# A change to a kernel

A Trainium2 kernel in raw Bass. Each change is traced through the code before it is run; then its result is given, and at the end why.

## The inputs

From the reference program:

~~~python
kernel_name = 'mk_seq_preln_d1_jaxref_r8_e99c20'
~~~

The reference program's inputs, by name, type and shape:

~~~text
L0_attn_hidden_size: float32 [2, 1024, 512]
L0_attn_Wq_c: float32 [192, 512]
L0_attn_bq_c: float32 [192]
L0_attn_Wq_up: float32 [6144, 192]
L0_attn_bq_up: float32 [6144]
L0_attn_Wkv_c: float32 [128, 512]
L0_attn_bkv_c: float32 [128]
L0_attn_Wkv_up: float32 [8192, 64]
L0_attn_bkv_up: float32 [8192]
L0_attn_Wo: float32 [512, 128]
L0_attn_bo: float32 [512]
L0_ffn_k0: bool [512, 512]
L0_ffn_s0: float32 []
L0_ffn_k1: bool [512, 512]
L0_ffn_s1: float32 []
L0_ffn_k2: bool [512, 512]
L0_ffn_s2: float32 []
~~~

## The kernel

This version passes the check below.

~~~python
from contextlib import ExitStack
import numpy as np
import concourse.bass as bass
from concourse import mybir
F32 = mybir.dt.float32
F32R = mybir.dt.float32r
U8 = mybir.dt.uint8
ACT = mybir.ActivationFunctionType
ALU = mybir.AluOpType
AX = mybir.AxisListType
ds = bass.ds
P = 128
NH = 32
NOPE, ROPE, VH = 128, 64, 128
QHEAD = NOPE + ROPE
QL, KVL = 192, 64
QB = QL - P
HID = 512
KT = HID // P
BATCH, SEQ = 2, 1024
TOK = BATCH * SEQ
TT = TOK // P
BLK = 512
NB = TOK // BLK
UN = BLK // P
KEYT = SEQ // P
NG = NB * NH
EPS = 1e-5
SCALE = float(1.0 / np.sqrt(QHEAD))
EXC = round(HID * 0.8)
INH = float(np.float32(-0.8 / (1.0 - 0.8)))
R_WK, R_BK, R_BQ, R_QR, R_N = 256, 320, 321, 322, 450
HG = 4
def f32(ap):
    return ap.bitcast(F32)
def prepare(nc, dram, keep):
    with ExitStack() as ctx:
        sb = lambda n, s, d=F32: ctx.enter_context(nc.sbuf_tensor(n, s, d))
        ps = lambda n: ctx.enter_context(nc.psum_tensor(n, [P, 512], F32))
        sem = lambda n: ctx.enter_context(nc.semaphore(n))
        raw = [sb(f"raw{i}", [P, HG, R_N]) for i in range(2)]
        full = sb("w_full", [P, HG, 2, P])
        high = sb("w_high", [P, HG, 2, P], F32R)
        split = [sb(f"w_split{i}", [P, HG, 3, P], F32R) for i in range(2)]
        wcA, wcB, bqk = sb("wcA", [P, NH]), sb("wcB", [P, NH]), sb("bqk", [P, NH])
        bqr = sb("bqr", [P, NH])
        x_all = sb("x_all", [P, TT, HID])
        xn = [sb(f"xn{i}", [P, HID]) for i in range(2)]
        xnT = sb("xnT", [P, KT, TOK])
        wqc, wkvc = sb("wqc", [P, KT, 2 * P]), sb("wkvc", [P, KT, P])
        pb = sb("proj_bias", [P, 3])
        st, mv = sb("st", [P, TT, 6]), sb("mv", [P, TT, 2])
        std, rstd = sb("std", [P, TT]), sb("rstd", [P, TT])
        eps, ones = sb("eps", [P, 1]), sb("ones", [P, P])
        kvf, qaf, qbf = sb("kvf", [P, BLK]), sb("qaf", [P, BLK]), sb("qbf", [P, BLK])
        psA, psB, psC = ps("psA"), ps("psB"), ps("psC")
        psT = [ps("psT0"), ps("psT1")]
        psN, psD = ps("psN"), ps("psD")
        raw_in = [sem(f"raw_in{i}") for i in range(2)]
        split_out = [sem(f"split_out{i}") for i in range(2)]
        x_in = [sem(f"x_in{i}") for i in range(NB)]
        bias_in, w_in, absorbed, emptied, split_done, const = (
            sem(n) for n in ("bias_in", "w_in", "absorbed", "emptied", "split_done", "const"))
        step, std_done, xn_ready, xn_used, xnT_ready = (
            sem(n) for n in ("step", "std_done", "xn_ready", "xn_used", "xnT_ready"))
        proj_done, proj_out, c_done, n_done, c_out = (
            sem(n) for n in ("proj_done", "proj_out", "c_done", "n_done", "c_out"))
        groups = NH // HG
        W = 66
        vA = psA[:, 0:HG * W].rearrange("p (h c) -> p h c", c=W)
        vB = psB[:, 0:HG * W].rearrange("p (h c) -> p h c", c=W)
        vC = psC[:, 0:HG * 2].rearrange("p (h c) -> p h c", c=2)
        ident = keep["ident"]
        block = ctx.enter_context(nc.Block())
        @block.gpsimd
        def _(pool):
            for free in (emptied, xnT_ready, proj_out, c_out, split_done, xn_used, *split_out):
                pool.sem_inc(free, 1)
            nc.gpsimd.memset(ident[:], 0.0).then_inc(const, 1)
            nc.gpsimd.memset(ones[:], 1.0).then_inc(const, 1)
            nc.gpsimd.memset(eps[:], EPS).then_inc(const, 1)
            pool.wait_ge(const, 3)
            nc.gpsimd.affine_select(out=ident[:], in_=ident[:], compare_op=ALU.not_equal, fill=1.0, base=0,
                                    pattern=[[-1, P]], channel_multiplier=1).then_inc(const, 1)
        @block.sync
        def _(sp):
            def load(g, i):
                sp.dma_start(raw[i][:], dram["raw"][g].rearrange("p (h c) -> p h c", h=HG)).then_inc(raw_in[i], 16)
            def store(g, i):
                sp.dma_start(dram["weff"][g].rearrange("h p c -> p h c"),
                             f32(split[i][:].rearrange("p h t c -> p h (t c)"))).then_inc(split_out[i], 16)
            load(0, 0)
            load(1, 1)
            sp.dma_start(bqr[P - ROPE:P, :], dram["bqrT"]).then_inc(bias_in, 16)
            for n in range(NB):
                sp.dma_start(x_all[:, UN * n:UN * (n + 1), :],
                             dram["x"][n * BLK:(n + 1) * BLK, :].rearrange("(t p) d -> p t d", p=P)).then_inc(x_in[n], 16)
            sp.dma_start(wqc[:], dram["wqcT"].rearrange("(k p) c -> p k c", p=P)).then_inc(w_in, 16)
            sp.dma_start(wkvc[:], dram["wkvcT"].rearrange("(k p) c -> p k c", p=P)).then_inc(w_in, 16)
            sp.dma_start(pb[:], dram["pb"]).then_inc(w_in, 16)
            with sp.Fori(0, groups // 2 - 1) as g2:
                for i in range(2):
                    sp.wait_ge(split_done, 2 * g2 + i + 2)
                    store(2 * g2 + i, i)
                    load(2 * g2 + i + 2, i)
            for i in range(2):
                sp.wait_ge(split_done, groups + i)
                store(groups - 2 + i, i)
            for i in range(2):
                sp.wait_ge(split_out[i], 16 * (groups // 2) + 1)
        @block.tensor
        def _(pe):
            mm = nc.tensor.matmul
            with pe.Fori(0, groups // 2) as g2:
                for i in range(2):
                    pe.wait_ge(raw_in[i], 16 * (g2 + 1))
                    pe.wait_ge(emptied, 2 * g2 + i + 1)
                    for h in range(HG):
                        right = raw[i][:, h, R_WK:R_WK + W]
                        mm(vA[:, h, :], raw[i][:, h, 0:P], right, start=True, stop=True)
                        mm(vB[:, h, :], raw[i][:, h, P:2 * P], right, start=True, stop=True)
                        last = mm(vC[0:KVL, h, :], raw[i][:, h, R_WK:R_BK], raw[i][:, h, R_BK:R_QR],
                                  start=True, stop=True)
                    last.then_inc(absorbed, 1)
            pe.wait_ge(const, 4)
            with pe.Fori(0, TT // 2) as t2:
                for i in range(2):
                    if i == 0:
                        pe.wait_ge(xnT_ready, 2 * t2 + 1)
                    pe.wait_ge(xn_ready, 2 * t2 + i + 1)
                    for k in range(KT):
                        last = nc.tensor.transpose(psT[i][:, k * P:(k + 1) * P], xn[i][:, k * P:(k + 1) * P], ident[:])
                    last.then_inc(xn_used, 1)
            pe.wait_ge(xnT_ready, TT + 1)
            pe.wait_ge(w_in, 48)
            with pe.Fori(0, NB) as n:
                pe.wait_ge(proj_out, 3 * n + 1)
                for out, w, c in ((psA, wkvc, 0), (psB, wqc, 0), (psC, wqc, P)):
                    for k in range(KT):
                        last = mm(out[:], w[:, k, c:c + P], xnT[:, k, ds(n * BLK, BLK)], start=(k == 0), stop=(k == KT - 1))
                    last.then_inc(proj_done, 1)
                pe.wait_ge(proj_out, 3 * n + 4)
                pe.wait_ge(c_out, 2 * n + 1)
                for u in range(UN):
                    tok = slice(u * P, (u + 1) * P)
                    out = psD[:, u * NH:(u + 1) * NH]
                    mm(out, qaf[:, tok], wcA[:], start=True, stop=False)
                    mm(out, qbf[0:QB, tok], wcB[0:QB, :], start=False, stop=False)
                    last = mm(out, ones[:], bqk[:], start=False, stop=True)
                last.then_inc(c_done, 1)
                for u in range(UN):
                    tok = slice(u * P, (u + 1) * P)
                    last = nc.tensor.transpose(psN[:, u * KVL:(u + 1) * KVL], kvf[0:KVL, tok], ident[0:KVL, 0:KVL])
                last.then_inc(n_done, 1)
        @block.scalar
        def _(act):
            with act.Fori(0, groups // 2) as g2:
                for i in range(2):
                    act.wait_ge(absorbed, 2 * g2 + i + 1)
                    act.wait_ge(split_done, 2 * g2 + i + 1)
                    heads = ds((2 * g2 + i) * HG, HG)
                    nc.scalar.activation(full[:, :, 0, 0:KVL], vA[:, :, 0:KVL], ACT.Copy, scale=SCALE)
                    nc.scalar.activation(full[:, :, 1, 0:KVL], vB[:, :, 0:KVL], ACT.Copy, scale=SCALE)
                    nc.scalar.activation(wcA[:, heads], vA[:, :, KVL], ACT.Copy, scale=SCALE)
                    nc.scalar.activation(wcB[:, heads], vB[:, :, KVL], ACT.Copy, scale=SCALE)
                    nc.scalar.activation(keep["beff"][0:KVL, heads], vC[0:KVL, :, 1], ACT.Copy,
                                         scale=SCALE).then_inc(emptied, 1)
            act.wait_ge(step, TT * 2)
            act.wait_ge(const, 3)
            nc.scalar.activation(std[:], mv[:, :, 1], ACT.Sqrt, bias=eps[:]).then_inc(std_done, 1)
            with act.Fori(0, TT // 2) as t2:
                for i in range(2):
                    act.wait_ge(xn_used, 2 * t2 + i + 2)
                    nc.scalar.activation(xnT[:, :, ds((2 * t2 + i) * P, P)],
                                         psT[i][:].rearrange("p (k c) -> p k c", k=KT), ACT.Copy).then_inc(xnT_ready, 1)
            act.wait_ge(w_in, 48)
            with act.Fori(0, NB) as n:
                act.wait_ge(c_out, 2 * n + 1)
                for j, (out, src) in enumerate(((kvf, psA), (qaf, psB), (qbf, psC))):
                    act.wait_ge(proj_done, 3 * n + j + 1)
                    nc.scalar.activation(out[:], src[:], ACT.Identity, bias=pb[:, j:j + 1]).then_inc(proj_out, 1)
        @block.vector
        def _(dve):
            v = nc.vector
            done = sem("dve_done")
            count = [0]
            def link(ins):
                count[0] += 1
                ins.then_inc(done, 1)
                dve.wait_ge(done, count[0])
            dve.wait_ge(bias_in, 16)
            link(v.tensor_scalar(keep["beff"][KVL:P, :], bqr[KVL:P, :], SCALE, None, ALU.mult))
            per = 4
            with dve.Fori(0, groups // 2) as g2:
                for i in range(2):
                    g = 2 * g2 + i
                    base = 1 + per * g
                    dve.wait_ge(split_done, g + 1)
                    heads = ds(g * HG, HG)
                    dve.wait_ge(raw_in[i], 16 * (g2 + 1))
                    v.scalar_tensor_tensor(out=bqk[:, heads], in0=raw[i][:, :, R_BK], scalar=SCALE,
                                           in1=raw[i][:, :, R_BQ], op0=ALU.mult, op1=ALU.mult)
                    v.tensor_scalar(full[:, :, :, KVL:P], raw[i][:, :, R_QR:R_N].rearrange("p h (s c) -> p h s c", s=2),
                                    SCALE, None, ALU.mult).then_inc(done, 1)
                    dve.wait_ge(emptied, g + 2)
                    dve.wait_ge(done, base + 1)
                    v.tensor_copy(high[:], full[:]).then_inc(done, 1)
                    dve.wait_ge(split_out[i], 16 * g2 + 1)
                    v.tensor_copy(split[i][:, :, 0, :], full[:, :, 0, :]).then_inc(done, 1)
                    v.tensor_copy(split[i][0:QB, :, 2, :], full[0:QB, :, 1, :]).then_inc(done, 1)
                    dve.wait_ge(done, base + 4)
                    v.tensor_tensor(split[i][:, :, 1, :], full[:, :, 0, :], f32(high[:, :, 0, :]), ALU.subtract)
                    v.tensor_tensor(split[i][QB:P, :, 2, :], full[QB:P, :, 1, :], f32(high[QB:P, :, 1, :]),
                                    ALU.subtract).then_inc(split_done, 1)
            for t in range(TT):
                if t % UN == 0:
                    dve.wait_ge(x_in[t // UN], 16)
                v.bn_stats(st[:, t, :], x_all[:, t, :]).then_inc(step, 1)
            dve.wait_ge(step, TT)
            for t in range(TT):
                v.bn_aggr(mv[:, t, :], st[:, t, :]).then_inc(step, 1)
            dve.wait_ge(std_done, 1)
            v.reciprocal(rstd[:], std[:]).then_inc(step, 1)
            dve.wait_ge(step, 2 * TT + 1)
            with dve.Fori(0, TT // 2) as t2:
                for i in range(2):
                    t = 2 * t2 + i
                    if i == 0:
                        dve.wait_ge(xn_used, 2 * t2 + 1)
                    v.tensor_scalar(xn[i][:], x_all[:, ds(t, 1), :].rearrange("p o d -> p (o d)"),
                                    mv[:, ds(t, 1), 0], rstd[:, ds(t, 1)], ALU.subtract, ALU.mult).then_inc(xn_ready, 1)
            with dve.Fori(0, NB) as n:
                tok = ds(n * BLK, BLK)
                for j, (src, rows, hi, lo) in enumerate(((kvf, P, "kvTH", "kvTL"), (qaf, P, "qaH", "qaL"), (qbf, QB, "qbH", "qbL"))):
                    dve.wait_ge(proj_out, 3 * n + j + 2)
                    v.tensor_copy(keep[hi][:, tok], src[:]).then_inc(step, 1)
                    dve.wait_ge(step, 2 * TT + 1 + 4 * n + j + 1)
                    v.tensor_tensor(keep[lo][0:rows, tok], src[0:rows, :], f32(keep[hi][0:rows, tok]), ALU.subtract)
                dve.wait_ge(c_done, n + 1)
                v.tensor_copy(keep["c_all"][:, ds(n * NH * UN, NH * UN)].rearrange("p (h u) -> p u h", h=NH),
                              psD[:, 0:UN * NH].rearrange("p (u h) -> p u h", u=UN)).then_inc(c_out, 1)
                dve.wait_ge(n_done, n + 1)
                four = psN[:, 0:UN * KVL].rearrange("p (u c) -> p u c", u=UN)
                v.tensor_copy(keep["kvn"][:, ds(UN * n, UN), 0:KVL], four).then_inc(step, 1)
                dve.wait_ge(step, 2 * TT + 1 + 4 * n + 4)
                v.tensor_tensor(keep["kvn"][:, ds(UN * n, UN), KVL:P], four, f32(keep["kvn"][:, ds(UN * n, UN), 0:KVL]),
                                ALU.subtract).then_inc(c_out, 1)
def event(g, k):
    if isinstance(g, int):
        if g == -1:
            return 1
        if g == NG or (g == NG - 1 and k > 6):
            return 9 * g + k - 3
    return 9 * g + k - 2
def bank(g, k, par):
    return event(g, k) % 2 if isinstance(g, int) else (par + k) % 2
def attention(nc, dram, keep):
    with ExitStack() as ctx:
        sb = lambda n, s, d=F32: ctx.enter_context(nc.sbuf_tensor(n, s, d))
        sem = lambda n: ctx.enter_context(nc.semaphore(n))
        weff = [sb(f"weff{i}", [P, 3, P], F32R) for i in range(2)]
        wv = [sb(f"wv{i}", [P, VH]) for i in range(2)]
        wvH = [sb(f"wvH{i}", [P, VH], F32R) for i in range(2)]
        wvHL = [sb(f"wvHL{i}", [P, VH], F32R) for i in range(2)]
        qeH = [sb(f"qeH{i}", [P, BLK], F32R) for i in range(2)]
        qeL = [sb(f"qeL{i}", [P, BLK], F32R) for i in range(2)]
        prob = [sb(f"prob{i}", [P, SEQ]) for i in range(UN)]
        PTH = [sb(f"PTH{i}", [P, KEYT, BLK], F32R) for i in range(2)]
        PTL = [sb(f"PTL{i}", [P, KEYT, BLK], F32R) for i in range(2)]
        onorm, onormH, onormLH = sb("onorm", [P, BLK]), sb("onormH", [P, BLK], F32R), sb("onormLH", [P, BLK], F32R)
        recip_row = [sb(f"recip_row{i}", [P, BLK]) for i in range(2)]
        mx, shift, rs, recip = (sb(n, [P, 2 * UN]) for n in ("mx", "shift", "rs", "recip"))
        bv, ones = sb("bv", [NH, VH]), sb("ones_row", [NH, BLK])
        unit = sb("unit_tile", [P, VH])
        S = ctx.enter_context(nc.psum_tensor("S", [P, 2, SEQ], F32))
        X = ctx.enter_context(nc.psum_tensor("X", [P, 2, BLK], F32))
        O = ctx.enter_context(nc.psum_tensor("O", [P, BLK], F32))
        V = ctx.enter_context(nc.psum_tensor("V", [P, BLK], F32))
        weff_in = [sem(f"weff_in{i}") for i in range(2)]
        wv_in = [sem(f"wv_in{i}") for i in range(2)]
        row_in = [sem(f"row_in{i}") for i in range(2)]
        names = ("bv_in", "ones_set", "scores_ready", "max_ready", "shift_ready", "probs_ready", "x_filled",
                 "high_out", "low_out", "recip_ready", "recip_out", "pv_done", "onorm_ready", "wv_done", "vsum_out",
                 "wv_split", "onorm_high", "onorm_low")
        (bv_in, ones_set, scores_ready, max_ready, shift_ready, probs_ready, x_filled, high_out, low_out,
         recip_ready, recip_out, pv_done, onorm_ready, wv_done, vsum_out,
         wv_split, onorm_high, onorm_low) = (sem(n) for n in names)
        ident = keep["ident"]
        block = ctx.enter_context(nc.Block())
        def steps(eng, body, after=2):
            for b in range(NB):
                for h in (0, 1):
                    body(b * NH + h, b, h, h)
                with eng.Fori(1, NH // 2 - 1) as pair:
                    for par in range(2):
                        body(b * NH + 2 * pair + par, b, 2 * pair + par, par)
                for h in (NH - 2, NH - 1):
                    body(b * NH + h, b, h, h % 2)
            for g in range(NG, NG + after):
                body(g, NB, g - NG, g % 2)
        def exists(g):
            return not isinstance(g, int) or 0 <= g < NG
        def turns(g, par):
            return g // 2 + 1 if isinstance(g, int) else (g - par) // 2 + 1
        @block.sync
        def _(sp):
            def load(g, weights, par):
                if not isinstance(g, int) or g >= 2:
                    sp.wait_ge(x_filled, event(g - 3, 6))
                sp.dma_start(f32(weff[par][:].rearrange("p t c -> p (t c)")), weights).then_inc(weff_in[par], 16)
            load(0, dram["weff_h"][0], 0)
            load(1, dram["weff_h"][1], 1)
            two_on = dram["weff_h"][2:NH]
            sp.dma_start(bv[:], dram["bv"]).then_inc(bv_in, 16)
            def body(g, b, h, par):
                if exists(g - 1):
                    last = 1 - par
                    sp.wait_ge(recip_ready, g)
                    with nc.allow_non_contiguous_dma(reason="512 numbers, turned from columns into a row"):
                        sp.dma_start(dram["row"][last].rearrange("(u p) -> p u", p=P),
                                     recip[:, last * UN:(last + 1) * UN]).then_inc(recip_out, 16)
                    sp.wait_ge(recip_out, 16 * g)
                    sp.dma_start(recip_row[last][:], dram["row"][last].partition_broadcast(P)).then_inc(row_in[last], 16)
                if exists(g + 2):
                    load(g + 2, two_on[h] if not isinstance(g, int) else dram["weff_h"][(h + 2) % NH], par)
            steps(sp, body, after=1)
        @block.gpsimd
        def _(pool):
            copied = sem("wv_copied")
            nc.gpsimd.memset(ones[:], 1.0).then_inc(ones_set, 1)
            nc.gpsimd.memset(unit[:], 1.0).then_inc(ones_set, 1)
            pool.wait_ge(ones_set, 2)
            def body(g, b, h, par):
                if exists(g):
                    if not isinstance(g, int) or g >= 2:
                        pool.wait_ge(wv_split, g - 1)
                    pool.dma_start(wv[par][:], dram["wv"][h]).then_inc(wv_in[par], 16)
                if exists(g - 1):
                    i = 1 - par
                    if not isinstance(g, int) or g >= 3:
                        pool.wait_ge(wv_done, g - 2)
                    pool.wait_ge(wv_in[i], 16 * turns(g - 1, i))
                    nc.gpsimd.tensor_tensor(wvH[i][:], wv[i][:], unit[:], ALU.mult).then_inc(copied, 1)
                    nc.gpsimd.tensor_tensor(wvHL[i][0:KVL, :], wv[i][0:KVL, :], unit[0:KVL, :], ALU.mult)
                    pool.wait_ge(copied, g)
                    nc.gpsimd.tensor_tensor(wvHL[i][KVL:P, :], wv[i][KVL:P, :], f32(wvH[i][KVL:P, :]),
                                            ALU.subtract).then_inc(wv_split, 1)
                if exists(g - 2):
                    pool.wait_ge(onorm_high, g - 1)
                    nc.gpsimd.tensor_tensor(onormLH[0:KVL, :], onorm[0:KVL, :], f32(onormH[0:KVL, :]),
                                            ALU.subtract).then_inc(onorm_low, 1)
            steps(pool, body)
        @block.tensor
        def _(pe):
            mm = nc.tensor.matmul
            def free_bank(g, k, par):
                if not isinstance(g, int) or event(g, k) > 2:
                    pe.wait_ge(low_out, event(g, k) - 2)
                return X[:, bank(g, k, par), :]
            def project_queries(g, par):
                out = free_bank(g, 6, par)
                nxt = g + 1
                pe.wait_ge(weff_in[1 - par], 16 * turns(nxt, 1 - par))
                b = nxt // NH if isinstance(g, int) else block_now[0]
                tok = slice(b * BLK, (b + 1) * BLK)
                w = weff[1 - par]
                mm(out, w[:, 0, :], keep["qaH"][:, tok], start=True, stop=False)
                mm(out, w[:, 0, :], keep["qaL"][:, tok], start=False, stop=False)
                mm(out, w[:, 1, :], keep["qaH"][:, tok], start=False, stop=False)
                mm(out, w[:, 2, :], keep["qbH"][:, tok], start=False, stop=False)
                mm(out, w[0:QB, 2, :], keep["qbL"][0:QB, tok], start=False, stop=True).then_inc(x_filled, 1)
            def transposes(g, par, unit, k, part):
                out = free_bank(g, k, par)
                for j in range(4):
                    last = nc.tensor.transpose(out[:, j * P:(j + 1) * P],
                                               prob[unit][:, (4 * part + j) * P:(4 * part + j + 1) * P], ident[:])
                last.then_inc(x_filled, 1)
            block_now = [0]
            project_queries(-1, 1)
            def body(g, b, h, par):
                block_now[0] = b
                on, one, two = exists(g), exists(g - 1), exists(g - 2)
                def scores(u):
                    if u == 0:
                        pe.wait_ge(low_out, event(g - 1, 6))
                    if not isinstance(g, int) or 4 * g + u >= 2:
                        pe.wait_ge(probs_ready, 4 * g + u - 1)
                    q = slice(u * P, (u + 1) * P)
                    for c in range(2):
                        keys = slice((b // 2) * SEQ + c * BLK, (b // 2) * SEQ + (c + 1) * BLK)
                        out = S[:, u % 2, c * BLK:(c + 1) * BLK]
                        mm(out, qeH[par][:, q], keep["kvTH"][:, keys], start=True, stop=False)
                        mm(out, qeH[par][:, q], keep["kvTL"][:, keys], start=False, stop=False)
                        last = mm(out, qeL[par][:, q], keep["kvTH"][:, keys], start=False, stop=True)
                    last.then_inc(scores_ready, 1)
                def pv(back, first, end):
                    batch = ((g - back) // NH if isinstance(g, int) else b) // 2
                    for n in range(first, end):
                        kt, src = n // 2, (PTH, PTL)[n % 2]
                        ins = mm(O[:], keep["kvn"][:, batch * KEYT + kt, :], src[par if back == 2 else 1 - par][:, kt, :],
                                 start=(n == 0), stop=(n == 2 * KEYT - 1))
                    if end == 2 * KEYT:
                        ins.then_inc(pv_done, 1)
                if on:
                    scores(0)
                if one:
                    pe.wait_ge(probs_ready, 4 * g - 1)
                    transposes(g, par, 2, 0, 0)
                if two:
                    pe.wait_ge(low_out, event(g - 1, 3))
                    pv(2, 8, 10)
                if one:
                    transposes(g, par, 2, 1, 1)
                if two:
                    pv(2, 10, 12)
                    pv(2, 12, 16)
                if on:
                    scores(1)
                if one:
                    pe.wait_ge(probs_ready, 4 * g)
                    transposes(g, par, 3, 2, 0)
                if one:
                    transposes(g, par, 3, 3, 1)
                if on:
                    scores(2)
                    pe.wait_ge(probs_ready, 4 * g + 1)
                    transposes(g, par, 0, 4, 0)
                if one:
                    if not isinstance(g, int) or g >= 2:
                        pe.wait_ge(onorm_ready, g - 1)
                    pe.wait_ge(low_out, event(g, 2))
                    pv(1, 0, 2)
                if on:
                    transposes(g, par, 0, 5, 1)
                if one:
                    pv(1, 2, 4)
                if two:
                    pe.wait_ge(wv_split, g - 1)
                    pe.wait_ge(onorm_high, g - 1)
                    pe.wait_ge(onorm_low, g - 1)
                    mm(V[:], wvH[par][:], onormH[:], start=False, stop=False)
                    mm(V[:], wvHL[par][:], onormLH[:], start=False, stop=isinstance(h, int) and h == 1).then_inc(wv_done, 1)
                if one:
                    pv(1, 4, 6)
                if exists(g + 1) and on:
                    project_queries(g, par)
                if on:
                    scores(3)
                    pe.wait_ge(probs_ready, 4 * g + 2)
                    transposes(g, par, 1, 7, 0)
                if one:
                    pv(1, 6, 8)
                if on:
                    transposes(g, par, 1, 8, 1)
                if isinstance(h, int) and h == 1 and on:
                    if b:
                        pe.wait_ge(vsum_out, b)
                    else:
                        pe.wait_ge(bv_in, 16)
                        pe.wait_ge(ones_set, 1)
                    mm(V[:], bv[:], ones[:], start=True, stop=False)
            steps(pe, body)
        @block.scalar
        def _(act):
            def high(g, k, par, u, part, p):
                act.wait_ge(x_filled, event(g, k))
                nc.scalar.activation(PTH[p][:, 4 * part:4 * part + 4, u * P:(u + 1) * P],
                                     X[:, bank(g, k, par), :].rearrange("p (k c) -> p k c", k=4), ACT.Copy).then_inc(high_out, 1)
            def high_q(g, h, par):
                act.wait_ge(x_filled, event(g, 6))
                nc.scalar.activation(qeH[1 - par][:], X[:, bank(g, 6, par), :], ACT.Identity,
                                     bias=keep["beff"][:, ds(h, 1)]).then_inc(high_out, 1)
            high_q(-1, 0, 1)
            def body(g, b, h, par):
                on, one = exists(g), exists(g - 1)
                def exp(u):
                    col = par * UN + u
                    act.wait_ge(shift_ready, 4 * g + u + 1)
                    nc.scalar.activation(prob[u][:], S[:, u % 2, :], ACT.Exp, bias=shift[:, col:col + 1],
                                         accum_out=rs[:, col:col + 1]).then_inc(probs_ready, 1)
                for u in range(2):
                    if u == 1 and exists(g - 2):
                        if not isinstance(g, int) or g >= 3:
                            act.wait_ge(wv_done, g - 2)
                        act.wait_ge(onorm_ready, g - 1)
                        nc.scalar.activation(onormH[:], onorm[:], ACT.Copy)
                        nc.scalar.activation(onormLH[KVL:P, :], onorm[0:KVL, :], ACT.Copy).then_inc(onorm_high, 1)
                    if one:
                        high(g, 2 * u, par, 2 + u, 0, 1 - par)
                        high(g, 2 * u + 1, par, 2 + u, 1, 1 - par)
                    if on:
                        exp(u)
                if on:
                    if not isinstance(g, int) or g >= 2:
                        act.wait_ge(pv_done, g - 1)
                    high(g, 4, par, 0, 0, par)
                    high(g, 5, par, 0, 1, par)
                    exp(2)
                    if exists(g + 1):
                        high_q(g, h + 1 if not isinstance(g, int) else (h + 1) % NH, par)
                    high(g, 7, par, 1, 0, par)
                    high(g, 8, par, 1, 1, par)
                    exp(3)
            steps(act, body)
        @block.vector
        def _(dve):
            v = nc.vector
            def low(g, k, par, u, part, p):
                dve.wait_ge(high_out, event(g, k))
                at = (slice(None), slice(4 * part, 4 * part + 4), slice(u * P, (u + 1) * P))
                v.tensor_tensor(PTL[p][at], X[:, bank(g, k, par), :].rearrange("p (k c) -> p k c", k=4), f32(PTH[p][at]),
                                ALU.subtract).then_inc(low_out, 1)
            def low_q(g, h, par):
                dve.wait_ge(high_out, event(g, 6))
                v.scalar_tensor_tensor(out=qeL[1 - par][:], in0=X[:, bank(g, 6, par), :], scalar=keep["beff"][:, ds(h, 1)],
                                       in1=f32(qeH[1 - par][:]), op0=ALU.add, op1=ALU.subtract).then_inc(low_out, 1)
            low_q(-1, 0, 1)
            def body(g, b, h, par):
                on, one, two = exists(g), exists(g - 1), exists(g - 2)
                def maximum(u):
                    col = par * UN + u
                    dve.wait_ge(scores_ready, 4 * g + u + 1)
                    v.reduce_max(mx[:, col:col + 1], S[:, u % 2, :], AX.X).then_inc(max_ready, 1)
                def negated(u):
                    col = par * UN + u
                    bias = keep["c_all"][:, ds((b * NH + h) * UN + u, 1)]
                    dve.wait_ge(max_ready, 4 * g + u + 1)
                    v.scalar_tensor_tensor(out=shift[:, col:col + 1], in0=mx[:, col:col + 1], scalar=bias, in1=bias,
                                           op0=ALU.add, op1=ALU.subtract, reverse1=True).then_inc(shift_ready, 1)
                for u in range(2):
                    if u == 1 and two:
                        dve.wait_ge(pv_done, g - 1)
                        dve.wait_ge(row_in[par], 16 * turns(g - 2, par))
                        if not isinstance(g, int) or g >= 3:
                            dve.wait_ge(wv_done, g - 2)
                        v.tensor_tensor(onorm[:], O[:], recip_row[par][:], ALU.mult).then_inc(onorm_ready, 1)
                    if on:
                        maximum(u)
                    if one:
                        low(g, 2 * u, par, 2 + u, 0, 1 - par)
                    if on:
                        negated(u)
                    if one:
                        low(g, 2 * u + 1, par, 2 + u, 1, 1 - par)
                    if u == 0 and one:
                        dve.wait_ge(probs_ready, 4 * g)
                        if not isinstance(g, int) or g >= 3:
                            dve.wait_ge(recip_out, 16 * (g - 2))
                        v.reciprocal(recip[:, (1 - par) * UN:(2 - par) * UN],
                                     rs[:, (1 - par) * UN:(2 - par) * UN]).then_inc(recip_ready, 1)
                if isinstance(h, int) and h == 1 and b:
                    dve.wait_ge(wv_done, b * NH)
                    v.tensor_copy(keep["vsum"][:, (b - 1) * BLK:b * BLK], V[:]).then_inc(vsum_out, 1)
                if on:
                    for u in (2, 3):
                        k = 4 if u == 2 else 7
                        if u == 3 and exists(g + 1):
                            low_q(g, h + 1 if not isinstance(g, int) else (h + 1) % NH, par)
                        maximum(u)
                        low(g, k, par, u - 2, 0, par)
                        negated(u)
                        low(g, k + 1, par, u - 2, 1, par)
            steps(dve, body)
def feed_forward(nc, dram, keep):
    with ExitStack() as ctx:
        sb = lambda n, s, d=F32: ctx.enter_context(nc.sbuf_tensor(n, s, d))
        ps = lambda n: ctx.enter_context(nc.psum_tensor(n, [P, 512], F32))
        sem = lambda n: ctx.enter_context(nc.semaphore(n))
        flags = sb("flags", [P, 3, KT, HID], U8)
        w = sb("ffn_w", [P, 3, KT, HID], F32R)
        wo, bo = sb("wo", [P, HID]), sb("bo", [P, HID])
        sc, sc2 = sb("sc", [P, 3]), sb("sc2", [P, 3])
        row, row2 = sb("row", [P, KT]), sb("row2", [P, KT, 2])
        eps, spare = sb("eps4", [P, 1]), sb("spare", [P, 1])
        vs = sb("vs", [P, BLK])
        x1 = sb("x1", [P, TT, HID])
        xn2, y = sb("xn2", [P, UN, HID]), sb("y", [P, UN, HID])
        st, mv, std, rstd = sb("st4", [P, UN, 6]), sb("mv4", [P, UN, 2]), sb("std4", [P, UN]), sb("rstd4", [P, UN])
        aH = [sb(f"aH{i}", [P, KT, BLK], F32R) for i in range(3)]
        aL = [sb(f"aL{i}", [P, KT, BLK], F32R) for i in range(3)]
        hf = [sb(f"hf{i}", [P, BLK]) for i in range(2)]
        L = [ps(f"L{i}") for i in range(4)]
        C = [ps(f"C{i}") for i in range(4)]
        x_in = [sem(f"x1_in{n}") for n in range(NB)]
        names = ("c_in", "s_in", "k_in", "vs_ready", "projected", "turned", "layers_done", "row_ready", "const4", "w_ready",
                 "x_bo", "summed", "stats", "std4_done", "rstd4_done", "normed", "high_in", "split_in", "relu_done",
                 "split_h", "y_done", "stored")
        (c_in, s_in, k_in, vs_ready, projected, turned, layers_done, row_ready, const, w_ready, x_bo, summed, stats, std_done,
         rstd_done, normed, high_in, split_in, relu_done, split_h, y_done, stored) = (sem(n) for n in names)
        ident = keep["ident"]
        block = ctx.enter_context(nc.Block())
        def turns(eng, head, tail):
            head(0)
            with eng.Fori(0, NB - 1) as n:
                tail(n, n + 1)
            tail(NB - 1, None)
        @block.sync
        def _(sp):
            sp.dma_start(wo[:], dram["woT"]).then_inc(c_in, 16)
            sp.dma_start(bo[:], dram["bo"].partition_broadcast(P)).then_inc(c_in, 16)
            for n in range(NB):
                sp.dma_start(x1[:, UN * n:UN * (n + 1), :],
                             dram["x"][n * BLK:(n + 1) * BLK, :].rearrange("(t p) d -> p t d", p=P)).then_inc(x_in[n], 16)
            with sp.Fori(0, NB) as n:
                sp.wait_ge(y_done, UN * n + UN + 1)
                sp.dma_start(dram["out"][ds(n * BLK, BLK), :].rearrange("(t p) d -> p t d", p=P), y[:]).then_inc(stored, 16)
            sp.wait_ge(stored, 16 * NB + 1)
        @block.gpsimd
        def _(pool):
            for free in (stored, y_done):
                pool.sem_inc(free, 1)
            nc.gpsimd.memset(row[:], 1.0).then_inc(row_ready, 1)
            nc.gpsimd.memset(eps[:], EPS).then_inc(row_ready, 1)
            pool.wait_ge(row_ready, 2)
            nc.gpsimd.affine_select(out=row[:], in_=row[:], compare_op=ALU.is_ge, fill=INH, base=EXC - 1,
                                    pattern=[[-P, KT]], channel_multiplier=-1).then_inc(row_ready, 1)
            pool.wait_ge(k_in, 48)
            nc.gpsimd.tensor_scalar(w[:, 0], flags[:, 0], 2.0, -1.0, ALU.mult, ALU.add).then_inc(w_ready, 1)
            pool.wait_ge(const, 1)
            for j in (1, 2):
                for k in range(KT):
                    last = nc.gpsimd.tensor_scalar(w[:, j, k, :], flags[:, j, k, :], row2[:, k, 0:1], row2[:, k, 1:2],
                                                   ALU.mult, ALU.add)
                last.then_inc(w_ready, 1)
        @block.tensor
        def _(pe):
            mm = nc.tensor.matmul
            pe.wait_ge(c_in, 32)
            def project(n):
                pe.wait_ge(vs_ready, n + 1)
                for t in range(UN):
                    mm(C[t][:], vs[:, t * P:(t + 1) * P], wo[:], start=True, stop=True).then_inc(projected, 1)
            def turn(n):
                pe.wait_ge(normed, UN * n + UN)
                for k in range(KT):
                    for t in range(UN):
                        last = nc.tensor.transpose(C[k][:, t * P:(t + 1) * P], xn2[:, t, k * P:(k + 1) * P], ident[:])
                    last.then_inc(turned, 1)
            def hidden(layer):
                for m in range(KT):
                    cols = slice(m * P, (m + 1) * P)
                    for k in range(KT):
                        mm(L[m][:], w[:, layer, k, cols], aH[layer][:, k, :], start=(k == 0), stop=False)
                        last = mm(L[m][:], w[:, layer, k, cols], aL[layer][:, k, :], start=False, stop=(k == KT - 1))
                    last.then_inc(layers_done, 1)
            def head(n):
                project(n)
                turn(n)
            def tail(n, nxt):
                pe.wait_ge(w_ready, 1)
                pe.wait_ge(y_done, UN * n + 1)
                pe.wait_ge(split_in, KT * n + KT)
                hidden(0)
                if nxt is not None:
                    project(nxt)
                pe.wait_ge(w_ready, 3)
                pe.wait_ge(split_h, 2 * KT * n + KT)
                hidden(1)
                if nxt is not None:
                    turn(nxt)
                pe.wait_ge(split_h, 2 * KT * n + 2 * KT)
                for t in range(UN):
                    tok = slice(t * P, (t + 1) * P)
                    for k in range(KT):
                        mm(L[t][:], aH[2][:, k, tok], w[:, 2, k, :], start=(k == 0), stop=False)
                        last = mm(L[t][:], aL[2][:, k, tok], w[:, 2, k, :], start=False, stop=(k == KT - 1))
                    last.then_inc(layers_done, 1)
            turns(pe, head, tail)
        @block.scalar
        def _(act):
            for j in range(3):
                act.dma_start(flags[:, j], dram[f"k{j}"].rearrange("(k p) n -> p k n", p=P)).then_inc(k_in, 16)
                act.dma_start(sc[:, j:j + 1], dram[f"s{j}"].partition_broadcast(P)).then_inc(s_in, 16)
            def copy_sum(n):
                nc.scalar.activation(vs[:], keep["vsum"][:, ds(n * BLK, BLK)], ACT.Copy).then_inc(vs_ready, 1)
            def deviation(n):
                act.wait_ge(stats, 2 * UN * n + 2 * UN)
                nc.scalar.activation(std[:], mv[:, :, 1], ACT.Sqrt, bias=eps[:]).then_inc(std_done, 1)
            def high(n):
                for k in range(KT):
                    act.wait_ge(turned, KT * n + k + 1)
                    nc.scalar.activation(aH[0][:, k, :], C[k][:], ACT.Copy).then_inc(high_in, 1)
            def relu(n, layer):
                for m in range(KT):
                    i = layer * KT + m
                    act.wait_ge(layers_done, 3 * KT * n + i + 1)
                    if i >= 2:
                        act.wait_ge(split_h, 2 * KT * n + i - 1)
                    nc.scalar.activation(hf[m % 2][:], L[m][:], ACT.Relu, scale=sc2[:, layer:layer + 1])
                    nc.scalar.activation(aH[layer + 1][:, m, :], L[m][:], ACT.Relu,
                                         scale=sc2[:, layer:layer + 1]).then_inc(relu_done, 1)
            def head(n):
                copy_sum(n)
                act.wait_ge(row_ready, 3)
                deviation(n)
                high(n)
                act.wait_ge(const, 1)
            def tail(n, nxt):
                if nxt is not None:
                    act.wait_ge(projected, UN * nxt)
                    copy_sum(nxt)
                relu(n, 0)
                if nxt is not None:
                    deviation(nxt)
                relu(n, 1)
                if nxt is not None:
                    high(nxt)
            turns(act, head, tail)
        @block.vector
        def _(dve):
            v = nc.vector
            dve.wait_ge(s_in, 48)
            dve.wait_ge(row_ready, 3)
            v.tensor_scalar(sc2[:], sc[:], 2.0, None, ALU.mult)
            v.tensor_scalar(row2[:, :, 0], row[:], 2.0, None, ALU.mult)
            v.tensor_scalar(row2[:, :, 1], row[:], -1.0, None, ALU.mult).then_inc(const, 1)
            dve.wait_ge(c_in, 32)
            for n in range(NB):
                dve.wait_ge(x_in[n], 16)
                for t in range(UN * n, UN * (n + 1)):
                    last = v.tensor_tensor(x1[:, t, :], x1[:, t, :], bo[:], ALU.add)
                last.then_inc(x_bo, 1)
            dve.wait_ge(x_bo, NB)
            def norm(n):
                for t in range(UN):
                    row_t = x1[:, ds(UN * n + t, 1), :].rearrange("p o d -> p (o d)")
                    dve.wait_ge(projected, UN * n + t + 1)
                    v.tensor_tensor(row_t, C[t][:], row_t, ALU.add).then_inc(summed, 1)
                dve.wait_ge(summed, UN * n + UN)
                v.memset(spare[:], 0.0)
                for t in range(UN):
                    v.bn_stats(st[:, t, :], x1[:, ds(UN * n + t, 1), :].rearrange("p o d -> p (o d)")).then_inc(stats, 1)
                dve.wait_ge(stats, 2 * UN * n + UN)
                v.memset(spare[:], 0.0)
                for t in range(UN):
                    v.bn_aggr(mv[:, t, :], st[:, t, :]).then_inc(stats, 1)
                dve.wait_ge(std_done, n + 1)
                v.reciprocal(rstd[:], std[:]).then_inc(rstd_done, 1)
                dve.wait_ge(rstd_done, n + 1)
                for t in range(UN):
                    v.tensor_scalar(xn2[:, t, :], x1[:, ds(UN * n + t, 1), :].rearrange("p o d -> p (o d)"),
                                    mv[:, t, 0:1], rstd[:, t:t + 1], ALU.subtract, ALU.mult).then_inc(normed, 1)
            def low(n):
                for k in range(KT):
                    dve.wait_ge(high_in, KT * n + k + 1)
                    v.tensor_tensor(aL[0][:, k, :], C[k][:], f32(aH[0][:, k, :]), ALU.subtract).then_inc(split_in, 1)
            def split(n, layer):
                for m in range(KT):
                    dve.wait_ge(relu_done, 2 * KT * n + layer * KT + m + 1)
                    v.tensor_tensor(aL[layer + 1][:, m, :], hf[m % 2][:], f32(aH[layer + 1][:, m, :]),
                                    ALU.subtract).then_inc(split_h, 1)
            def head(n):
                norm(n)
                low(n)
            def tail(n, nxt):
                split(n, 0)
                if nxt is not None:
                    norm(nxt)
                split(n, 1)
                if nxt is not None:
                    low(nxt)
                dve.wait_ge(stored, 16 * n + 1)
                for t in range(UN):
                    dve.wait_ge(layers_done, 3 * KT * n + 2 * KT + t + 1)
                    v.scalar_tensor_tensor(out=y[:, t, :], in0=L[t][:], scalar=sc[:, 2:3],
                                           in1=x1[:, ds(UN * n + t, 1), :].rearrange("p o d -> p (o d)"),
                                           op0=ALU.mult, op1=ALU.add).then_inc(y_done, 1)
            turns(dve, head, tail)
def layer(nc, dram):
    with ExitStack() as ctx:
        sb = lambda c, n, s, d=F32: c.enter_context(nc.sbuf_tensor(n, s, d))
        keep = {"ident": sb(ctx, "ident", [P, P]), "vsum": sb(ctx, "vsum", [P, TOK])}
        with ExitStack() as inner:
            keep |= {
                "beff": sb(inner, "beff", [P, NH]), "c_all": sb(inner, "c_all", [P, NG * UN]),
                "kvTH": sb(inner, "kvTH", [P, TOK], F32R), "kvTL": sb(inner, "kvTL", [P, TOK], F32R),
                "kvn": sb(inner, "kvn", [P, TT, P], F32R),
                "qaH": sb(inner, "qaH", [P, TOK], F32R), "qaL": sb(inner, "qaL", [P, TOK], F32R),
                "qbH": sb(inner, "qbH", [P, TOK], F32R), "qbL": sb(inner, "qbL", [P, TOK], F32R),
            }
            prepare(nc, dram, keep)
            attention(nc, dram, keep)
        feed_forward(nc, dram, keep)
def laid_out(a):
    t = lambda n: np.asarray(a["L0_attn_" + n])
    wq = t("Wq_up").reshape(NH, QHEAD, QL)
    bq = t("bq_up").reshape(NH, QHEAD)
    wkv = t("Wkv_up").reshape(NH, NOPE + VH, KVL)
    bkv = t("bkv_up").reshape(NH, NOPE + VH)
    twice = np.r_[0:P, P:QL, P:QL]
    raw = np.concatenate([wq[:, :NOPE][:, :, twice], wkv[:, :NOPE], bkv[:, :NOPE, None], bq[:, :NOPE, None],
                          wq[:, NOPE:].transpose(0, 2, 1)[:, 0:P],
                          wq[:, NOPE:].transpose(0, 2, 1)[:, np.r_[P:QL, P:QL]]], axis=2)
    wvT = wkv[:, NOPE:].transpose(0, 2, 1)
    bqc = t("bq_c")
    out = {
        "x": t("hidden_size").reshape(TOK, HID),
        "raw": raw.reshape(NH // HG, HG, P, R_N).transpose(0, 2, 1, 3).reshape(NH // HG, P, HG * R_N),
        "bqrT": bq[:, NOPE:].T,
        "wqcT": t("Wq_c").T[:, twice], "wkvcT": t("Wkv_c").T,
        "pb": np.stack([t("bkv_c"), bqc[:P], bqc[np.r_[P:QL, P:QL]]], axis=1),
        "wv": np.concatenate([wvT, wvT], axis=1), "bv": bkv[:, NOPE:],
        "woT": t("Wo").T, "bo": t("bo"),
    }
    for j in range(3):
        out[f"k{j}"] = np.asarray(a[f"L0_ffn_k{j}"])
        out[f"s{j}"] = np.asarray(a[f"L0_ffn_s{j}"]).reshape(1)
    return {n: np.ascontiguousarray(v) for n, v in out.items()}
def kernel(**inputs):
    import concourse.bacc as bacc
    from concourse.bass_utils import run_bass_kernel_spmd
    nc = bacc.Bacc("TRN2", target_bir_lowering=False, num_devices=1)
    arrays = laid_out(inputs)
    dram = {n: nc.dram_tensor("in_" + n, v.shape, mybir.dt.from_np(v.dtype), kind="ExternalInput").ap()
            for n, v in arrays.items()}
    dram["out"] = nc.dram_tensor("out", (TOK, HID), F32, kind="ExternalOutput").ap()
    dram["weff"] = nc.dram_tensor("weff_scratch", (NH // HG, HG, P, 3 * P), F32, kind="Internal").ap()
    dram["weff_h"] = dram["weff"].rearrange("g h p c -> (g h) p c")
    dram["row"] = nc.dram_tensor("row_scratch", (2, BLK), F32, kind="Internal").ap()
    layer(nc, dram)
    r = run_bass_kernel_spmd(nc, [{"in_" + n: v for n, v in arrays.items()}], core_ids=[0])
    return r.results[0]["out"].reshape(BATCH, SEQ, HID)
~~~

## The check

Each version is built for the chip and then run in the instruction-level simulator with its race detector on. The run must end, and the outputs must be finite and agree with the reference within bounds. A version can fail by a data race, a semaphore race, a deadlock, NaN or inf, wrong values, a read of memory that it has not written, or a refusal by the build. The simulator fills memory that was never written with NaN and refuses most reads of bytes that still belong to an earlier tile. The race detector takes semaphore waits and drains, with what follows from them, as order. Queue order serves between TensorE's matmuls and transposes, except in the row-tile case below; on another engine it does not order a compute instruction's write after an earlier compute instruction's read, whatever the distance. It also counts as data races, when nothing orders them, two engines on one PSUM bank and 32-partition quadrant, reads included; two matmuls from different row tiles of one tiling mode into one bank and quadrant; and two Pool instructions in which different Q7 cores both read or both write the same 16 partitions, the cores being counted from each operand's start partition. A wait on an engine's compute instruction covers its earlier compute instructions. Most reads of SBUF or PSUM bytes last written under another tensor's name are refused, padding included.

## Change 1, to the kernel above

~~~diff
--- before.py
+++ after.py
@@ -346,7 +346,7 @@
                     nc.gpsimd.tensor_tensor(wvHL[i][KVL:P, :], wv[i][KVL:P, :], f32(wvH[i][KVL:P, :]),
                                             ALU.subtract).then_inc(wv_split, 1)
                 if exists(g - 2):
-                    pool.wait_ge(onorm_high, g - 1)
+                    pool.wait_ge(onorm_high, 2 * g - 3)
                     nc.gpsimd.tensor_tensor(onormLH[0:KVL, :], onorm[0:KVL, :], f32(onormH[0:KVL, :]),
                                             ALU.subtract).then_inc(onorm_low, 1)
             steps(pool, body)
@@ -434,16 +434,16 @@
                     transposes(g, par, 0, 5, 1)
                 if one:
                     pv(1, 2, 4)
-                if two:
-                    pe.wait_ge(wv_split, g - 1)
-                    pe.wait_ge(onorm_high, g - 1)
-                    pe.wait_ge(onorm_low, g - 1)
-                    mm(V[:], wvH[par][:], onormH[:], start=False, stop=False)
-                    mm(V[:], wvHL[par][:], onormLH[:], start=False, stop=isinstance(h, int) and h == 1).then_inc(wv_done, 1)
                 if one:
                     pv(1, 4, 6)
                 if exists(g + 1) and on:
                     project_queries(g, par)
+                if two:
+                    pe.wait_ge(wv_split, g - 1)
+                    pe.wait_ge(onorm_high, 2 * g - 2)
+                    pe.wait_ge(onorm_low, g - 1)
+                    mm(V[:], wvH[par][:], onormH[:], start=False, stop=False)
+                    mm(V[:], wvHL[par][:], onormLH[:], start=False, stop=isinstance(h, int) and h == 1).then_inc(wv_done, 1)
                 if on:
                     scores(3)
                     pe.wait_ge(probs_ready, 4 * g + 2)
@@ -479,15 +479,14 @@
                     nc.scalar.activation(prob[u][:], S[:, u % 2, :], ACT.Exp, bias=shift[:, col:col + 1],
                                          accum_out=rs[:, col:col + 1]).then_inc(probs_ready, 1)
                 for u in range(2):
+                    if one:
+                        high(g, 2 * u, par, 2 + u, 0, 1 - par)
+                        high(g, 2 * u + 1, par, 2 + u, 1, 1 - par)
                     if u == 1 and exists(g - 2):
                         if not isinstance(g, int) or g >= 3:
                             act.wait_ge(wv_done, g - 2)
                         act.wait_ge(onorm_ready, g - 1)
-                        nc.scalar.activation(onormH[:], onorm[:], ACT.Copy)
-                        nc.scalar.activation(onormLH[KVL:P, :], onorm[0:KVL, :], ACT.Copy).then_inc(onorm_high, 1)
-                    if one:
-                        high(g, 2 * u, par, 2 + u, 0, 1 - par)
-                        high(g, 2 * u + 1, par, 2 + u, 1, 1 - par)
+                        nc.scalar.activation(onormH[:], onorm[:], ACT.Copy).then_inc(onorm_high, 1)
                     if on:
                         exp(u)
                 if on:
@@ -495,6 +494,9 @@
                         act.wait_ge(pv_done, g - 1)
                     high(g, 4, par, 0, 0, par)
                     high(g, 5, par, 0, 1, par)
+                if exists(g - 2):
+                    nc.scalar.activation(onormLH[KVL:P, :], onorm[0:KVL, :], ACT.Copy).then_inc(onorm_high, 1)
+                if on:
                     exp(2)
                     if exists(g + 1):
                         high_q(g, h + 1 if not isinstance(g, int) else (h + 1) % NH, par)
~~~

### Trace

1. Hunks, in order.
   - Pool: the wait before the `onormLH[0:KVL, :]` subtract goes from `onorm_high >= g - 1` to `2 * g - 3`.
   - PE: the two `V` matmuls, with waits on `wv_split`, `onorm_high` (now `2 * g - 2`) and `onorm_low`, move from before `pv(1, 4, 6)` to after `project_queries(g, par)`.
   - ACT: `high(g, 2..3)` now precede the `onormH` copy at u=1, which gets its own `onorm_high` increment.
   - ACT: the `onormLH[KVL:P, :]` copy moves behind `high(g, 4)` and `high(g, 5)`, with a second increment.

2. Do the new `onorm_high` counts match? Each body with `exists(g - 2)` adds two. At g=2 the onormH copy makes 1 and the onormLH copy 2; Pool waits for 1, PE for 2. At g=33 they make 63 and 64; the waits are 63 and 64. At g=129 (the last, NG+1) they make 255 and 256; the waits are 255 and 256. The counts agree, and only ACT increments this semaphore.

3. Can Pool overwrite `onormLH[0:KVL]` while PE still reads the previous head's? ACT runs `act.wait_ge(wv_done, g - 2)` before the onormH copy for g >= 3. The V matmuls of body g-1 are the (g-2)th increment, so Pool's wait inherits that order. The same wait covers ACT's write to `onormLH[KVL:P]` later on its queue. Closed, including g=129, where Pool's own `wv_done` wait is absent.

4. Can DVE rewrite `onorm` before the delayed ACT copy reads it? DVE at body g+1 waits `wv_done, g - 1`, posted by PE's V matmul of body g, which waits `onorm_high, 2 * g - 2`, the delayed copy itself, and `onorm_low`, Pool's read. The write is ordered behind both readers.

5. Does moving `high(g, 2)` and `high(g, 3)` ahead of the onormH copy stall ACT? They need PE's transposes 2 and 3, whose `free_bank` waits ask for lows 0 and 1. DVE issues `low(g, 0)` and `low(g, 1)` at u=0, before its `onorm` product. No cycle arises there.

6. Middle trip, ordinary body (say g=10): can PE reach the moved V matmuls? `project_queries` calls `free_bank(g, 6, par)`, which waits `low_out >= event(g, 6) - 2`, that is event(g, 4) = 9g+2 = 92. DVE's `low(g, 4)` comes at u=2 and needs `scores_ready` from `scores(2)`, issued earlier, and `high(g, 4)`, which needs transposes 4 and `pv_done, g - 1`, both earlier on PE. The delayed onormLH copy needs only transposes 5, also earlier. This body proceeds.

7. The exceptional body is h=1 with b>0, first at g=33, b=1. DVE does, between its u=0,1 loop and its u=2,3 loop:
   `dve.wait_ge(wv_done, b * NH)`, so it needs `wv_done >= 32`.
   The V matmuls of body g make `wv_done` = g-1, so 32 comes only from body 33's own pair. At that point PE has posted 31.

8. Where is PE in body 33? `exists(34)` and `on` hold, so `project_queries(33, 1)` runs first and waits for `low_out >= event(33, 6) - 2` = (297+4)-2 = 299. DVE's lows through `low(33, 3)` give event(33, 3) = 298. Increment 299 is `low(33, 4)`, inside `for u in (2, 3)`, after the `wv_done` wait. So PE waits for 299 from DVE, while DVE waits for 32 from PE, behind that wait on PE's queue.

9. Could anything else raise either count? `low_out` is incremented only in `low` and `low_q`, and `low_q` for event 6 comes later still, at u=3. `wv_done` is incremented only by the second V matmul. Each engine's stream carries its waits in the written order, so neither passes the other. In the earlier order the V pair came before `project_queries`; transposes 5 needed only event(33, 3) = 298, already posted.

10. Does the opening or tail matter? At g=1, b=0, so `and b` skips the DVE wait and `two` is false. At g=128 and 129, `on` is false, so `project_queries` is skipped. Block 0's Fori and its g=30, 31 run; g=32 has h=0 and no vsum copy. The V group order, with the stop at h=1 and then `mm(V[:], bv[:], ones[:], start=True...)`, is unchanged.

11. Weighing: the buffer reuse and semaphore counts hold, and no earlier fault was found in bodies 0 to 32. The PE and DVE cycle at g=33 does not depend on timing. The forecast is a deadlock at the second token block's head 1.

Verdict before the run: it deadlocks (chance of passing: 3 in 100).

### Result

The version deadlocked.

~~~text
DeadlockException: Deadlock detected!
simulate(): machine quiescent with 22 timeline(s) still parked — deadlock:
  core 0 I-2208: parked on SemWait { wait: SyncWait { sync_type: semaphore, id: 139, ant_name: Some("low_out"), wait_mode: sem_ge_imm, wait_value: Some(299), wait_reg: None }, receive_overhead_ns: 12 }
  core 0 I-4551: parked on SemWait { wait: SyncWait { sync_type: semaphore, id: 135, ant_name: Some("shift_ready"), wait_mode: sem_ge_imm, wait_value: Some(135), wait_reg: None }, receive_overhead_ns: 8 }
  core 0 I-5741: parked on SemWait { wait: SyncWait { sync_type: semaphore, id: 144, ant_name: Some("wv_done"), wait_mode: sem_ge_imm, wait_value: Some(32), wait_reg: None }, receive_overhead_ns: 7 }
[cut]
~~~

## Trying a fix

Steps 7 and 8 found it: `low_out` 299 is PE's `free_bank` wait, `wv_done` 32 DVE's wait before its copy, and `shift_ready` 135 ACT's `exp(2)` behind them. DVE must issue `low(33, 4)` first; moving its `V` copy below the lows keeps the moved matmuls.

~~~diff
--- before.py
+++ after.py
@@ -551,7 +551,4 @@
                         v.reciprocal(recip[:, (1 - par) * UN:(2 - par) * UN],
                                      rs[:, (1 - par) * UN:(2 - par) * UN]).then_inc(recip_ready, 1)
-                if isinstance(h, int) and h == 1 and b:
-                    dve.wait_ge(wv_done, b * NH)
-                    v.tensor_copy(keep["vsum"][:, (b - 1) * BLK:b * BLK], V[:]).then_inc(vsum_out, 1)
                 if on:
                     for u in (2, 3):
@@ -563,4 +560,7 @@
                         negated(u)
                         low(g, k + 1, par, u - 2, 1, par)
+                if isinstance(h, int) and h == 1 and b:
+                    dve.wait_ge(wv_done, b * NH)
+                    v.tensor_copy(keep["vsum"][:, (b - 1) * BLK:b * BLK], V[:]).then_inc(vsum_out, 1)
             steps(dve, body)
 def feed_forward(nc, dram, keep):
~~~

`low(33, 4)` now posts 299, so PE reaches the `V` pair. PE asks for `vsum_out` only after transposes 8, so DVE's lows need nothing behind that wait. The bias matmul still waits for the copy before it overwrites `V`. Outside `if on`, body 129 keeps its last copy. Counts and space stay the same; the remaining risk is a hazard in the moved ACT copies that the deadlock hid. Chance of passing: 93 in 100.

The patched version passed the check.

The pass confirms that the cycle of body 33 is gone, and that bodies 65, 97 and 129, which take the same branch, also end; the version was not run on a chip. The patch cures the fault and keeps all of change 1. It gives up an overlap: PE's bias matmul at h=1, and what follows it, now waits for `low(g, 8)` too. With the copy between the u=2 and u=3 turns, its wait for the copy would bring in only the lows up to `low(g, 5)`.

## Why change 1 failed

The deciding rule comes from the code: each engine meets its waits in written order. Before change 1 the V pair stood ahead of `project_queries`, and its inputs needed no low past event 298, so DVE's early wait could be met.

The Trainium skill's page on debugging hangs names an unsatisfiable set of semaphore waits as a cause of hangs, so a chip would hang too (not run).

The trace in hindsight. The forecast was right. Steps 7 and 8 decided it, and they hold. Recounting gives event(33, 6) = 301, event(33, 4) = 299 and event(33, 3) = 298, and `onorm_high` ends at 256 after 128 bodies. The first result settles the cycle of steps 7 to 9. The pass of the patched version, which leaves the `onorm_high` counts and the delayed `onormLH` copy as change 1 wrote them, agrees with steps 2 to 4 for the simulator.

To carry over. When an instruction that signals a semaphore is moved later on its queue past another wait, look in every iteration, the special ones included, for an engine that waits on that signal before it produces, itself or through another engine, what the passed wait needs.
